# A change to a kernel

A Trainium2 kernel in raw Bass. Each change is traced through the code before it is run; then its result is given, and at the end why.

## The inputs

The reference program's inputs, by name, type and shape:

~~~text
L0_attn_x: float32 [4, 256, 256]
L0_attn_Wq: float32 [128, 256]
L0_attn_Wk: float32 [128, 256]
L0_attn_Wv: float32 [256, 256]
L0_attn_Wog: float32 [256, 256]
L0_attn_Wig: float32 [8, 256]
L0_attn_big: float32 [8]
L0_attn_Wfg: float32 [8, 256]
L0_attn_bfg: float32 [8]
L0_attn_gamma: float32 [8, 32]
L0_attn_Wout: float32 [256, 256]
L0_ffn_router_w: float32 [16, 256]
L0_ffn_expert_bias: float32 [16]
L0_ffn_gate_proj: float32 [16, 256, 224]
L0_ffn_up_proj: float32 [16, 256, 224]
L0_ffn_down_proj: float32 [16, 224, 256]
L1_attn_Wq: float32 [128, 256]
L1_attn_Wk: float32 [128, 256]
L1_attn_Wkg1: float32 [16, 256]
L1_attn_Wkg2: float32 [128, 16]
L1_attn_bkg2: float32 [128]
L1_attn_Wv: float32 [256, 256]
L1_attn_Wg: float32 [256, 256]
L1_attn_bg: float32 [256]
L1_attn_Wo: float32 [256, 256]
L1_ffn_gate_weight: float32 [32, 256]
L1_ffn_gate_up_proj: float32 [32, 192, 256]
L1_ffn_down_proj: float32 [32, 256, 96]
L1_ffn_layer_alpha: float32 []
~~~

## The kernel

This version passes the check below. Parts that the changes do not touch are left out, as marked.

~~~python
import itertools
from contextlib import ExitStack
import concourse.bass as bass
from concourse import mybir
ALU = mybir.AluOpType
ACT = mybir.ActivationFunctionType
F32 = mybir.dt.float32
F32R = mybir.dt.float32r
BF16 = mybir.dt.bfloat16
U32 = mybir.dt.uint32
I32 = mybir.dt.int32
AX_X = mybir.AxisListType.X
P = 128
BANK = 512
def build_kernel(nc, a, out):
    B, S, D = a["x"].shape
    T = B * S
    NT = T // P
    KD = D // P
    TB = S // P
    HALF = NT // 2
    NH0 = 8
    DV0 = D // NH0
    DQ0 = P // NH0
    CAP = 15.0
    EPS_M = 1e-6
    NH1 = 16
    DV1 = D // NH1
    DK1 = P // NH1
    GATE_NORM = 16.0
    KSCALE = 128.0 ** -0.5
    EPS_G = 1e-5
    EPS_LN = 1e-5
    TAU = 0.05
    E0, I0 = a["gateup0"].shape[0], a["gateup0"].shape[2] // 2
    PAIR, QUAD = 2, 4
    E1, I1 = a["gateup1"].shape[0] * QUAD, a["gateup1"].shape[2] // 2 // QUAD
    V0, O0, Q0, K0, IG0, FG0 = 0, D, 2 * D, 2 * D + P, 2 * D + 2 * P, 2 * D + 2 * P + 32
    W0C = FG0 + 32
    V1, G1, Q1, K1, Z1 = 0, D, 2 * D, 2 * D + P, 2 * D + 2 * P
    W1C = Z1 + P
    with ExitStack() as ctx:
        def sb(name, shape, dt=F32):
            return ctx.enter_context(nc.sbuf_tensor(name, shape, dt))
        def sem(name):
            return ctx.enter_context(nc.semaphore(name))
        PS = ctx.enter_context(nc.psum_tensor("PS", [P, 8, BANK], F32))
        def bank(n):
# ... lines 49 to 54 stand in the diff
        ident = sb("ident", [P, P])
        identb = sb("identb", [P, P], BF16)
        futb = sb("futb", [P, P], BF16)
        zb = sb("zb", [P, BANK], BF16)
        head_masks = sb("head_masks", [P, 4])
        gate_b = sb("gate_b", [P, 2])
        gate_bs = sb("gate_bs", [P, 2])
        gamma = sb("gamma", [P, KD])
        bias_r0 = sb("bias_r0", [P, E0])
        alpha = sb("alpha", [P, 1])
        bkg = sb("bkg", [P, 1])
        bg = sb("bg", [1, D])
        wkg2 = sb("wkg2", [16, P])
        iota_e = sb("iota_e", [P, E1])
        first8 = sb("first8", [P, 8])
        sums = sb("sums", [P, E0 + E1 + NH1])
        wr_sum = sums[:, 0:E0 + E1]
        head_sum = sums[:, E0 + E1:E0 + E1 + NH1]
        block2 = sb("block2", [P, 2, 2 * NH1])
        sel0 = sb("sel0", [P, B * NH0], F32R)
        rep1 = sb("rep1", [P, 8, P], F32R)
        earlier = sb("earlier", [P, P], BF16)
# ... lines 77 to 84 stand in the diff
        XL = sb("XL", [P, KD, T], F32R)
        HTH, HTL = XH, XL
        OGATE = sb("OGATE", [P, NT, D])
        HC = sb("HC", [P, NT, D])
        QT = sb("QT", [P, T])
        LT = QT[0:2 * (E0 + E1), :]
        VXC = NT * NH0 * (DV0 + 1)
        FA_WORDS = KD * T + KD * W0C + VXC + DV0 + 2 * T + KD * D + 2 * BANK
        SQ = sb("SQ", [P, 4, D])
        FA = sb("FA", [P, FA_WORDS])
        at = 0
        def take(n):
            nonlocal at
            at += n
            return FA[:, at - n:at]
        XT = take(KD * T).rearrange("p (k t) -> p k t", k=KD)
        W0T = take(KD * W0C).rearrange("p (k n) -> p k n", k=KD)
        VXF = take(VXC + DV0)
        VX = VXF[:, 0:VXC].rearrange("p (t h v) -> p t h v", t=NT, h=NH0)
        KTE = take(T)
        KTO = take(T)
        AOT = take(2 * BANK).rearrange("p (n c) -> p n c", n=2)
        WO0T = take(KD * D).rearrange("p (k n) -> p k n", k=KD)
        at = 0
        DEC = take(T)
        KT = take(T)
        STATE = take(2 * T).rearrange("p (s t) -> p s t", s=2)
        QS = take(2 * T).rearrange("p (s t) -> p s t", s=2)
        OT = take(KD * T).rearrange("p (k t) -> p k t", k=KD)
        GLA_WORDS = at
        packed_at = FA[:, 0:NT * E0 * TOP0].rearrange("p (t e k) -> p t e k", t=NT, e=E0)
        packed_sum = FA[:, 512:512 + NT * TOP0]
        packed_off = FA[:, 576:576 + E0]
        passed = FA[0:1, 1024:1024 + TABLE * E0].rearrange("p (i e) -> p i e", i=TABLE)
# ... lines 119 to 127 stand in the diff
        MD = 2 * D
        SLOT = 2 * MG + 2 * MD
        EW3 = sb("EW3", [P, 2 * SLOT + max(2 * KD * W0C, 2 * KD * T)], F32R)
        RA = EW3[:, 2 * SLOT:]
        W3 = EW3[:, 0:3 * SLOT].rearrange("p (s c) -> p s c", s=3)
        W0H = RA[:, 0:KD * W0C].rearrange("p (k n) -> p k n", k=KD)
        W0L = RA[:, KD * W0C:2 * KD * W0C].rearrange("p (k n) -> p k n", k=KD)
        VTH = RA[:, 0:KD * T].rearrange("p (k t) -> p k t", k=KD)
        VTL = RA[:, KD * T:2 * KD * T].rearrange("p (k t) -> p k t", k=KD)
        DR = D + E0
        WO0H = sb("WO0H", [P, KD, DR], F32R)
        WO0L = sb("WO0L", [P, KD, DR], F32R)
        W1T = XB[:, :, :].rearrange("p t d -> p (t d)")[:, 0:KD * W1C].rearrange("p (k n) -> p k n", k=KD)
        W1H = sb("W1H", [P, KD, W1C], F32R)
        W1L = sb("W1L", [P, KD, W1C], F32R)
        WO1T = HC[:, 0:KD, :]
        WO1H = sb("WO1H", [P, KD, D], F32R)
        WO1L = sb("WO1L", [P, KD, D], F32R)
        WRT = sb("WRT", [P, KD, E0 + E1])
        WRC = E0 + E1
        WRS = sb("WRS", [P, KD, 2 * WRC], F32R)
        GI = sb("GI", [P, S])
        GF = sb("GF", [P, S])
        slots_f = GI[:, 0:NT * TOP0]
        ranked = GF[:, 0:HALF * E0 * TOP0].rearrange("p (t e k) -> p t e k", t=HALF, e=E0)
        etiles, elast, efirst = [GI[:, NT * TOP0 + n * E0:NT * TOP0 + (n + 1) * E0] for n in range(3)]
        NL = sb("NL", [P, S])
        AS = sb("AS", [P, S])
        MX = sb("MX", [P, S])
        rolled = NL[:, 0:P]
        NMH = sb("NMH", [P, S], F32R)
        NML = sb("NML", [P, S])
# ... lines 160 to 178 left out
        EQ = sb("EQ", [P, NT, E1])
# ... lines 180 to 183 left out
        slots, packed = [tix[:].rearrange("p t k -> p (t k)")[:, c:c + NT * TOP0] for c in (0, NT * TOP0)]
# ... lines 185 to 191 left out
        round_mark = sb("round_mark", [P, 3])
# ... lines 193 to 224 left out
        packed_ready = sem("packed_ready")
# ... lines 226 to 273 left out
        gu_done = sem("gu_done")
        sil_done = sem("sil_done")
        h_ready = sem("h_ready")
        ht_done = sem("ht_done")
        hhi_done = sem("hhi_done")
        hlo_done = sem("hlo_done")
        dn_done = sem("dn_done")
        g_mm = sem("g_mm")
        g_read = sem("g_read")
        kg_abs = sem("kg_abs")
        kg_ln = sem("kg_ln")
        kg_log_sigmoid = sem("kg_log_sigmoid")
        dec_ready = sem("dec_ready")
        z_ready = sem("z_ready")
        vt_mm = sem("vt_mm")
        vt_hi = sem("vt_hi")
        vt_lo = sem("vt_lo")
        og_mm = sem("og_mm")
        og_silu = sem("og_silu")
        vr_mm = sem("vr_mm")
        d1_done = sem("d1_done")
        s_done = sem("s_done")
        qs_done = sem("qs_done")
        qs_last = sem("qs_last")
        o_mm = sem("o_mm")
        qs_used = sem("qs_used")
        zero_set = sem("zero_set")
        xg_zero = sem("xg_zero")
        mask_ready = sem("mask_ready")
        rank_mm = sem("rank_mm")
        slots_ready = sem("slots_ready")
        tables_ready = sem("tables_ready")
# ... lines 306 to 312 stand in the diff
        sx_lo = sem("sx_lo")
        sgu_done = sem("sgu_done")
        ssil_done = sem("ssil_done")
        sh_ready = sem("sh_ready")
        sht_done = sem("sht_done")
        shh_done = sem("shh_done")
        shl_done = sem("shl_done")
# ... lines 320 to 325 stand in the diff
            def link(self, ins):
                ins.then_inc(self.s, 1)
                self.n += 1
                self.eng.wait_ge(self.s, self.n)
            def mark(self, ins):
                ins.then_inc(self.s, 1)
                self.n += 1
                return self.n
            def need(self, n):
                self.eng.wait_ge(self.s, n)
        def y_bank(t):
            return bank((2, 3, 4, 5, 6, 7, 0, 1)[t])
        def col(ap, n):
            return ap.unsqueeze(2).broadcast_to([P, ap.shape[1], n])
        def wait_past(eng, s, count):
            if not isinstance(count, int) or count > 0:
                eng.wait_ge(s, count)
        def wait_x(eng, n, t):
            before = (n - 1) * (NT // 2)
            if t // 2 % 2:
                eng.wait_ge(x_act, NT + before + 2 * (t // 4) + t % 2 + 1)
            else:
                eng.wait_ge(x_dve, before + 2 * (t // 4) + t % 2 + 1)
        class Moe:
            def __init__(self, n, E, I, pair, parts, chunks, top):
                self.n, self.E, self.I, self.pair, self.parts = n, E // (pair * parts), I * pair, pair, parts
                self.group = pair * parts
                self.top = top
                self.units = NT
                self.total = self.E * self.units
                self.body = 2 * self.units
                self.IC = chunks
                self.IP = self.I * parts // chunks
# ... lines 359 to 366 left out
            def buffers(self, par):
# ... lines 368 to 374 left out
                else:
                    g = [FA[:, 0:n], RA[:, 0:n], RA[:, n:2 * n]]
                    d = [FA[:, GLA_WORDS:GLA_WORDS + self.dcols], RA[:, 2 * n:2 * n + self.dcols],
# ... lines 378 to 420 left out
        def _(sp):
            sp.dma_start(XT, a["xT"].rearrange("(k p) t -> p k t", p=P)).then_inc(ld_xt, 16)
            sp.dma_start(W0T, a["w0T"].rearrange("(k p) n -> p k n", p=P)).then_inc(ld_w0, 16)
            consts = [(ident[:], a["ident"]), (identb[:], a["identb"]), (futb[:], a["futb"]),
                      (head_masks[:], a["head_masks"]), (gate_b[:], a["gate_b"]), (gamma[:], a["gamma"]),
                      (bias_r0[:], a["bias_r0"]), (alpha[:], a["alpha"]), (bkg[:], a["bkg"]), (bg[:], a["bg"]),
# ... lines 427 to 435 left out
            def load_expert(m, e, par, free_at):
# ... lines 437 to 440 left out
                sp.dma_start(land_g.rearrange("p (k c) -> p k c", k=KD),
                             gate_up[bass.ds(e, 1)].rearrange("o (k p) i -> p (o k) i", p=P)
                             ).then_inc(ld_exp[par], 16)
                sp.dma_start(land_d.rearrange("p (c d) -> p c d", d=D),
                             src[bass.ds(e, 1)].rearrange("o (c p) d -> p (o c) d", p=m.IP)
# ... lines 446 to 459 left out
        def _(pool):
# ... lines 461 to 471 left out
            ch.link(pool.memset(round_mark[:], 0.0))
# ... lines 473 to 483 left out
            def split_expert(m, par, loaded, free_at, ordinal):
# ... lines 485 to 487 left out
                pool.tensor_tensor(round_mark[:, 0:1], round_mark[:, 1:2], round_mark[:, 2:3], ALU.add)
# ... lines 489 to 498 left out
            for e in range(3):
                if e == 2:
                    pool.wait_ge(vo_mm, NT)
                split_expert(m, e, loads * (e // 2 + 1), None, e)
            pool.tensor_tensor(round_mark[:, 0:1], round_mark[:, 1:2], round_mark[:, 2:3], ALU.add).then_inc(gu_split, 3)
            ch.n += 6
            for t in range(NT):
                pool.wait_ge(hc_ready, t + 1)
                pool.tensor_tensor(OGATE[:, t, :], OGATE[:, t, :], HC[:, t, :], ALU.mult).then_inc(og_ready, 1)
            split(BGH, BGL, bg[:]).then_inc(w_split, 1)
            chained = ch.n - 6
            pool.wait_ge(xg_zero, 16)
            for t in range(NT):
                if t % HALF == 0:
                    pool.wait_ge(slots_ready, t // HALF + 1)
                pool.wait_ge(x_act, t + 1)
                for k in range(TOP0):
                    n = t * TOP0 + k
                    pool.indirect_dma_start(
                        out=xg, out_offset=bass.IndirectOffsetOnAxis(ap=slots[:, n:n + 1], axis=0),
                        in_=XB[:, t, :], in_offset=None).then_inc(scattered, 16)
            pool.wait_ge(tables_ready, 1)
            for e in range(3, m.E):
                free_at = pool.value_load(tiles_to[0:1, e - 3:e - 2], min_val=1, max_val=SLOT_TILES)
                g, gh, gl, d, dh, dl = m.slot(e)
                pool.wait_ge(ld_exp[e % 2], loads * (e // 2 + 1))
                pool.wait_ge(sgu_done, free_at)
                pool.tensor_tensor(round_mark[:, 0:1], round_mark[:, 1:2], round_mark[:, 2:3], ALU.add)
                pool.tensor_scalar(gh, g, 1.0, 0.0, ALU.mult, ALU.add).then_inc(pool_chain, 1)
                pool.wait_ge(pool_chain, chained + 2 * e + 1)
                pool.tensor_tensor(gl, g, gh.bitcast(F32), ALU.subtract).then_inc(gu_split, 1)
                pool.wait_ge(tiles_done, free_at)
                pool.tensor_tensor(round_mark[:, 0:1], round_mark[:, 1:2], round_mark[:, 2:3], ALU.add)
# ... lines 532 to 548 stand in the diff
            pool.wait_ge(q_ready, 4)
            g, gh, gl, d, dh, dl = m.buffers(0)
            done = chained + 2 * EB[1]
            for v in range(DV1):
                pool.wait_ge(s_done, v + 1)
                if v >= 2:
                    pool.wait_ge(qs_used, v - 1)
                c = slice(BANK if v == DV1 - 1 else 0, T)
                pool.tensor_tensor(QS[:, v % 2, c], STATE[:, v % 2, c], QT[:, c], ALU.mult).then_inc(qs_done, 1)
                if v == 1:
                    pool.wait_ge(ld_exp[0], had + loads)
                    pool.tensor_scalar(gh, g, 1.0, 0.0, ALU.mult, ALU.add).then_inc(pool_chain, 1)
                if v == 3:
                    pool.tensor_scalar(dh, d, 1.0, 0.0, ALU.mult, ALU.add).then_inc(pool_chain, 1)
                if v in (5, 7):
                    pool.wait_ge(pool_chain, done + 1)
                    c = slice((v - 5) // 2 * m.gcols // 2, (v - 3) // 2 * m.gcols // 2)
                    pool.tensor_tensor(gl[:, c], g[:, c], gh[:, c].bitcast(F32), ALU.subtract)
                if v == 9:
                    pool.wait_ge(pool_chain, done + 2)
                    pool.tensor_tensor(dl, d, dh.bitcast(F32), ALU.subtract).then_inc(exp_split, 1)
            pool.wait_ge(weights_ready, 2)
            split_expert(m, 1, had + loads, None, EB[1] + 1)
            with pool.Fori(1, m.E // 2) as i:
                for par in range(2):
                    split_expert(m, par, i * loads + (had + loads),
                                 i * m.body + (UB[1] + (par + 1) * m.units - m.body), i * 2 + (EB[1] + par))
        @block.scalar
        def _(act):
            ch = Counter(act, act_chain)
            warmed = itertools.count()
            def warm(func):
                c = next(warmed)
                act.activation(act_scratch[:, c:c + 1], ident[:, 0:1], func)
            act.wait_ge(ld_xt, 16)
            for k in range(KD):
                act.activation(XH[:, k, :], XT[:, k, :], ACT.Copy).then_inc(xt_hi, 1)
            act.wait_ge(v_centred, 1)
            act.activation(W0H[:, :, V0:V0 + D], W0T[:, :, V0:V0 + D], ACT.Copy).then_inc(w0v_hi, 1)
            act.wait_ge(gate_bias, 1)
            act.wait_ge(gate_mm, 1)
            act.activation(GI[:], bank(0)[:, 0:S], ACT.Tanh, bias=gate_bs[:, 0:1], scale=1.0 / CAP).then_inc(tanh_done, 1)
            act.wait_ge(zero_set, 1)
# ... lines 592 to 597 stand in the diff
            act.wait_ge(qk_mm, 2)
            for hf in range(2):
                act.activation(QT[:, hf * BANK:(hf + 1) * BANK], bank(2 + hf), ACT.Copy).then_inc(q_ready, 1)
            act.wait_ge(ones_set, 1)
            for t in range(NT):
                act.wait_ge(vo_mm, t + 1)
                act.activation(VX[:, t, :, 0:DV0], bank(6 + t % 2)[:, 0:D].rearrange("p (h v) -> p h v", h=NH0), ACT.Copy)
                act.activation(OGATE[:, t, :], bank(6 + t % 2)[:, D:2 * D], ACT.Sigmoid).then_inc(vo_done, 1)
            act.wait_ge(nl_ready, 1)
            act.activation(NL[:], NL[:], ACT.Exp).then_inc(floor_ready, 1)
            act.wait_ge(at_ready, 1)
            def square(t):
                act.wait_ge(hc_ready, t + 1)
                if t >= 4:
                    act.wait_ge(sq_read, t - 3)
                act.activation(SQ[:, t % 4, :], HC[:, t, :], ACT.Square).then_inc(sq_done, 1)
            def turned_hi(p):
                act.wait_ge(tp_done, p + 1)
                act.activation(HTH[:, :, 2 * p * P:(2 * p + 2) * P], bank(p % 2).rearrange("p (k c) -> p k c", k=KD), ACT.Copy
                               ).then_inc(hi_done, 1)
            def half_x(f):
                for t in range(f * HALF, (f + 1) * HALF):
                    act.wait_ge(lg_ready, t + 1)
                    act.activation(XB[:, t, :], y_bank(t)[:, 0:D], ACT.Identity, bias=nb[:, t:t + 1],
                                   scale=rstd[:, t:t + 1]).then_inc(x_act, 1)
            def half_rstd(f):
                tiles = slice(f * HALF, (f + 1) * HALF)
                act.wait_ge(ln_var, f + 1)
                act.activation(rstd[:, tiles], rv[:, tiles], ACT.Sqrt).then_inc(ln_rstd, 1)
            for u in range((B + 1) * NH0):
                b, h = u // NH0, u % NH0
                if b < B:
                    act.wait_ge(r_ready, u + 1)
# ... lines 631 to 667 left out
                        act.activation(dst[:, t, :], bank(4 + t // 2)[:, (t % 2) * D:(t % 2 + 1) * D], ACT.Identity,
                                       bias=nb[:, t:t + 1], scale=rstd[:, t:t + 1]).then_inc(x_act, 1)
                warm(ACT.Exp)
            def evacuate_logits():
                act.wait_ge(rt_mm, 1)
                act.activation(LT[:, 0:BANK], bank(0)[0:2 * WRC, :], ACT.Copy).then_inc(lt_read, 1)
            def router_exp(n, E):
                act.wait_ge(rt_max, n + 1)
                act.activation(PR[:, :, 0:E], LG[:, :, 0:E], ACT.Exp).then_inc(rt_exp, 1)
                warm(ACT.Silu)
            def moe_act(m):
                IP, I = m.IP, m.I
                def silu(pos, u, j):
                    s, q = (pos * m.parts + j) % 2, m.part(u, j)
                    act.wait_ge(gu_done, q + 1)
                    wait_past(act, h_ready, q - 1)
                    act.activation(SIL[:, s, 0:I], bank(s)[:, 0:I], ACT.Silu).then_inc(sil_done, 1)
                def hi(pos, u):
                    s = pos % 2
                    act.wait_ge(ht_done, u + 1)
                    wait_past(act, dn_done, u - 1)
                    act.activation(EHH[0:IP, s, 0:m.IC * P], bank(2 + s)[0:IP, 0:m.IC * P], ACT.Copy).then_inc(hhi_done, 1)
                run_units(act, m, silu, [(hi, 1)])
            room = xg.rearrange("(n p) d -> n p d", p=P)
            rows = {}
            row_regs = [act.alloc_register(f"row{j}") for j in range(ROWS_AT_ONCE)]
            def load_tile(i):
                if i % ROWS_AT_ONCE == 0:
                    act.load(row_regs, tile_rows[0:1, i:i + ROWS_AT_ONCE])
                    for j, reg in enumerate(row_regs):
                        rows[i + j] = act.snap(reg, min_val=0, max_val=E0 * NT - 1)
                act.dma_start(XG[:, i % 4, :], room[bass.ds(rows[i], 1)].rearrange("o p d -> p (o d)")
# ... lines 700 to 705 stand in the diff
                def tokens_hi(i):
                    act.wait_ge(sx_tp, i + 1)
                    c = slice((i % 8) * P, (i % 8 + 1) * P)
                    act.activation(XH[:, :, c], bank(2 + i % 2)[:, 0:D].rearrange("p (k c) -> p k c", k=KD), ACT.Copy
                                   ).then_inc(sx_hi, 1)
                act.wait_ge(tables_ready, 1)
                act.wait_ge(scattered, 16 * NT * TOP0)
                for i in range(3):
                    load_tile(i)
                tokens_hi(0)
                for i in range(N + 3):
                    if i + 1 < N:
                        tokens_hi(i + 1)
                    if i + 3 < N:
                        if i >= 1:
                            act.wait_ge(sx_tp, i)
                        load_tile(i + 3)
                    if i < N:
                        act.wait_ge(sgu_done, i + 1)
                        if i >= 2:
                            act.wait_ge(sh_ready, i - 1)
                        act.activation(SIL[:, i % 2, 0:I], bank(i % 2)[:, 0:I], ACT.Silu).then_inc(ssil_done, 1)
                    if 0 <= i - 1 < N:
                        v = i - 1
                        act.wait_ge(sht_done, v + 1)
                        if v >= 2:
                            act.wait_ge(tiles_done, v - 1)
                        act.activation(EHH[0:IP, v % 2, 0:IC * P], bank(4 + v % 2)[0:IP, 0:IC * P], ACT.Copy
                                       ).then_inc(shh_done, 1)
                    if 0 <= i - 3 < N:
                        store_tile(i - 3)
                    if 0 <= i - 2 < N:
                        v = i - 2
                        act.wait_ge(tiles_done, v + 1)
                        if v >= 4:
                            act.wait_ge(yg_st[v % 4], 16 * (v // 4))
                        act.activation(YO[:, v % 4, :], bank(6 + v % 2)[:, 0:D], ACT.Copy).then_inc(y_evac, 1)
            def layernorm_pairs(dst, hi):
                warm(ACT.Sqrt)
                for p in range(NT // 2):
# ... lines 746 to 748 left out
                    if p % 2:
                        act.wait_ge(ln_bias, LN_BASE[1] + p + 1)
                        for t in (2 * p, 2 * p + 1):
                            act.activation(dst[:, t, :], XB[:, t, :], ACT.Identity, bias=nb[:, t:t + 1],
# ... lines 753 to 767 left out
            act.activation(t3[:, :, 0:TOP0], t1[:, :, 0:TOP0], ACT.Exp).then_inc(rt_exp, 1)
# ... lines 769 to 809 left out
            layernorm(2, XB)
# ... lines 811 to 816 left out
        def _(dve):
            ch = Counter(dve, dve_chain)
            dve.memset(zb[:], 0.0).then_inc(zb_set, 1)
            dve.memset(EQ[:], 0.0).then_inc(zero_set, 1)
# ... lines 821 to 892 left out
            def early_guess():
                dve.wait_ge(sq_read, HALF)
                ch.link(dve.tensor_scalar(early, early, NH0 / D, EPS_M, ALU.mult, ALU.add))
                ch.link(dve.tensor_scalar(early_scale.bitcast(I32), early.bitcast(I32), -0.5, 1597463007.0, ALU.mult, ALU.add))
# ... lines 897 to 943 left out
            def half_picks(f):
# ... lines 945 to 953 left out
                shape = [P, HALF, E0, TOP0]
                with nc.allow_low_precision(reason="the picks are zero or one"):
                    ch.link(dve.tensor_tensor(picks[:, tiles], iota_e[:, 0:E0].unsqueeze(1).unsqueeze(3).broadcast_to(shape),
                                              tif[:, tiles, 0:TOP0].unsqueeze(2).broadcast_to(shape), ALU.is_equal))
                    dve.tensor_reduce(chosen[:, f * HALF * E0:(f + 1) * HALF * E0].rearrange("p (t e) -> p t e", t=HALF),
                                      picks[:, tiles], AX_X, ALU.add).then_inc(mask_ready, 1)
            def half_slots(f):
                n, shape = HALF * TOP0, [P, HALF, E0, TOP0]
                dve.wait_ge(rank_mm, f + 1)
                ranks = bank(2 + f)[:, 0:HALF * E0].rearrange("p (t e) -> p t e", t=HALF)
                ch.link(dve.tensor_tensor(ranked, picks[:, f * HALF:(f + 1) * HALF], ranks.unsqueeze(3).broadcast_to(shape),
# ... lines 965 to 968 left out
            def dispatch_constants():
                dve.memset(onesb, 1.0)
                dve.tensor_scalar(room_first, iota_e[0:1, 0:E0], float(T), None, ALU.mult)
# ... lines 972 to 974 left out
                ch.link(dve.tensor_scalar(tile_no[:, E1:TABLE], iota_e[0:1, 0:TABLE - E1], float(E1), None, ALU.add))
# ... lines 976 to 1093 left out
            def route1():
# ... lines 1095 to 1098 left out
                f8 = first8[:].unsqueeze(1).broadcast_to([P, NT, 8])
# ... lines 1100 to 1107 left out
            def combine(m, i):
# ... lines 1109 to 1115 left out
                each = lambda x: x[:, :, 0:k].unsqueeze(2).broadcast_to(shape)
                eq = EQ[:].rearrange("p t e -> p (t e)")[:, 0:NT * (e1 - e0) * k].rearrange(
# ... lines 1118 to 1120 left out
                if i % 3 == 0:
                    ins = dve.tensor_tensor(eq, iota_e[:, e0:e1].unsqueeze(1).unsqueeze(3).broadcast_to(shape),
# ... lines 1123 to 1129 left out
            def moe_dve(m):
                I, IP = m.I, m.IP
                W = I // m.pair
                def gate_up(pos, u, part):
# ... lines 1134 to 1138 left out
                    for j in range(m.pair):
# ... lines 1140 to 1142 left out
                        else:
                            round_ = (u - (UB[m.n] + pos)) // m.units
                            c = CW[:, t, bass.ds(round_ * m.group + e, 1)]
# ... lines 1146 to 1153 left out
                    c = slice(0, m.IC * P)
                    dve.tensor_tensor(EHL[0:IP, s, c], bank(2 + s)[0:IP, c], EHH[0:IP, s, c].bitcast(F32),
                                      ALU.subtract).then_inc(hlo_done, 1)
                run_units(dve, m, gate_up, [(lo, 1)], lambda slot: combine(m, 3 + slot))
                ch.need(combined[0])
            def tile_tables():
                counts = bank(3)[:, HALF * E0:(HALF + 1) * E0]
                big = float(1 << 23)
                ch.link(dve.tensor_scalar(etiles, counts, 63.25, 1.0 / P, ALU.add, ALU.mult))
                ch.link(dve.tensor_scalar(etiles, etiles, big, None, ALU.add))
                ch.link(dve.tensor_scalar(etiles, etiles, -big, 1.0, ALU.add, ALU.max))
                ch.link(dve.tensor_tensor_scan(elast, etiles, etiles, 0.0, ALU.add, ALU.max))
                dve.tensor_tensor(efirst, elast, etiles, ALU.subtract)
                shape = [1, TABLE, E0]
                dve.wait_ge(w_split, 5)
                dve.tensor_scalar(room_left, etiles[0:1, :], -1.0, float(NT), ALU.mult, ALU.add)
                ch.link(dve.tensor_tensor(passed, elast[0:1, :].unsqueeze(1).broadcast_to(shape),
                                          tile_no[:].unsqueeze(2).broadcast_to(shape), ALU.is_le))
                dve.tensor_reduce(tile_no_f, passed, AX_X, ALU.add)
                ch.link(dve.tensor_copy(tiles_to, elast[0:1, :]))
                ch.link(dve.tensor_scalar(tile_needs, tile_no_f, E0 - 1.0, 1.0, ALU.min, ALU.add))
                ch.link(dve.tensor_tensor(passed, passed, room_left.unsqueeze(1).broadcast_to(shape), ALU.mult))
                ch.link(dve.tensor_reduce(row_f, passed, AX_X, ALU.add))
                ch.link(dve.tensor_tensor(row_f, row_f, tile_no[:], ALU.add))
                dve.tensor_scalar(tile_rows, row_f, E0 * NT - 1.0, None, ALU.min).then_inc(tables_ready, 1)
            def pack_slots():
                shape = [P, NT, E0, TOP0]
                ch.link(dve.scalar_tensor_tensor(out=packed_off, in0=iota_e[:, 0:E0], scalar=-float(NT), in1=efirst,
                                                 op0=ALU.mult, op1=ALU.add))
                ch.link(dve.tensor_scalar(packed_off, packed_off, float(P), None, ALU.mult))
                ch.link(dve.tensor_tensor(packed_at, picks,
                                          packed_off.unsqueeze(1).unsqueeze(3).broadcast_to(shape), ALU.mult))
# ... lines 1186 to 1192 stand in the diff
                    dve.wait_ge(sx_hi, i + 1)
                    c = slice((i % 8) * P, (i % 8 + 1) * P)
                    dve.tensor_tensor(XL[:, :, c], bank(2 + i % 2)[:, 0:D].rearrange("p (k c) -> p k c", k=KD),
                                      XH[:, :, c].bitcast(F32), ALU.subtract).then_inc(sx_lo, 1)
                tokens_lo(0)
                for i in range(N + 1):
                    if i + 1 < N:
                        tokens_lo(i + 1)
                    if i < N:
                        dve.wait_ge(ssil_done, i + 1)
                        if i >= 2:
                            dve.wait_ge(sht_done, i - 1)
                        dve.tensor_tensor(HH[:, i % 2, 0:I], SIL[:, i % 2, 0:I], bank(i % 2)[:, I:2 * I], ALU.mult
                                          ).then_inc(sh_ready, 1)
                    if i >= 1:
                        v = i - 1
                        dve.wait_ge(shh_done, v + 1)
                        dve.tensor_tensor(EHL[0:IP, v % 2, 0:IC * P], bank(4 + v % 2)[0:IP, 0:IC * P],
                                          EHH[0:IP, v % 2, 0:IC * P].bitcast(F32), ALU.subtract).then_inc(shl_done, 1)
            def combine_tokens(dst, lo, hi):
# ... lines 1213 to 1221 stand in the diff
                                ins.then_inc(back_used, 1)
                            else:
                                ch.link(ins)
                        dve.wait_ge(back_used, t + 1)
                        stats = ch.mark(dve.bn_stats(st[:, t, :], XB[:, t, :]))
                    ch.need(stats)
                    for t in (2 * p, 2 * p + 1):
                        ins = dve.bn_aggr(mv[:, t, :], st[:, t, :])
                    ch.link(ins)
                    ch.link(dve.tensor_scalar(rv[:, two], mv[:, two, 1], EPS_LN, None, ALU.add))
                    dve.reciprocal(rv[:, two], rv[:, two]).then_inc(ln_var, 1)
                    dve.wait_ge(ln_rstd, LN_BASE[1] + p + 1)
                    dve.scalar_tensor_tensor(out=nb[:, two], in0=mv[:, two, 0], scalar=-1.0, in1=rstd[:, two],
                                             op0=ALU.mult, op1=ALU.mult).then_inc(ln_bias, 1)
                    if p % 2 == 0:
                        for t in (2 * p, 2 * p + 1):
                            dve.tensor_scalar(dst[:, t, :], XB[:, t, :], mv[:, t, 0:1], rstd[:, t:t + 1], ALU.subtract,
                                              ALU.mult).then_inc(x_dve, 1)
                    dve.wait_ge(hi_done, NT // 2 + p + 1)
                    ap = lambda x: x[:, :, p * 2 * P:(p + 1) * 2 * P].rearrange("p k (t c) -> p t k c", t=2)
                    for t in range(2):
                        ins = dve.tensor_tensor(ap(lo)[:, t], bank(p).rearrange("p (t k c) -> p t k c", t=2, k=KD)[:, t],
                                                ap(hi).bitcast(F32)[:, t], ALU.subtract)
                    ins.then_inc(lo_done, 1)
            dve.wait_ge(slots_ready, 2)
            dve.tensor_tensor(t1[:, :, 0:TOP0], top[:, :, 0:TOP0], top[:, :, 0:1].broadcast_to([P, NT, TOP0]),
                              ALU.subtract).then_inc(rt_max, 1)
            tile_tables()
            pack_slots()
            dve.wait_ge(rt_exp, 1)
            normalise(t2, t3, TOP0, None).then_inc(weights_ready, 1)
            dve.wait_ge(weights_ready, 1)
            sparse_dve()
            combine_tokens(XA, XL, XH)
            for hf in range(2):
                dve.wait_ge(g_mm, 3 + hf)
                dve.tensor_scalar(KG[:, hf * BANK:(hf + 1) * BANK], bank(6 + hf), bkg[:, 0:1], None,
                                  ALU.add).then_inc(g_read, 1)
            halves = [slice(hf * BANK, (hf + 1) * BANK) for hf in range(2)]
            for hf in range(2):
                dve.wait_ge(g_read, hf + 1)
                kg = KG[:, halves[hf]]
                dve.scalar_tensor_tensor(out=KGL[:, halves[hf]], in0=kg, scalar=-1.0, in1=kg, op0=ALU.mult,
                                         op1=ALU.max).then_inc(kg_abs, 1)
            def value_lo(k, b0):
                for hf in range(2):
                    dve.wait_ge(vt_hi, 2 * k + hf + 1)
                    c = slice(hf * BANK, (hf + 1) * BANK)
                    dve.tensor_tensor(VTL[:, k, c], bank(b0 + hf), VTH[:, k, c].bitcast(F32), ALU.subtract
                                      ).then_inc(vt_lo, 1)
            value_lo(0, 0)
            for hf in range(2):
                dve.wait_ge(kg_ln, hf + 1)
                kg = KG[:, halves[hf]]
                dve.scalar_tensor_tensor(out=kg, in0=kg, scalar=0.0, in1=KGL[:, halves[hf]], op0=ALU.min,
                                         op1=ALU.subtract).then_inc(kg_log_sigmoid, 1)
            def kv_product(v):
                dve.wait_ge(vr_mm, v + 1)
                dve.tensor_tensor(spread_v(v), KT, spread_v(v), ALU.mult).then_inc(d1_done, 1)
            spread_v = lambda v: PS[:, 2 * (v % 2):2 * (v % 2) + 2, :].rearrange("p k c -> p (k c)")
            dve.wait_ge(k_ready, 4)
            kv_product(0)
            dve.wait_ge(dec_ready, 2)
            ch.link(dve.memset(DEC.rearrange("p (b s) -> p b s", b=B)[:, :, 0:1], 0.0))
            for v in range(DV1):
                if v > 0:
                    kv_product(v)
                if v == LATE_VALUES_AT:
                    value_lo(1, 6)
                dve.wait_ge(d1_done, v + 1)
                if v >= 2:
                    dve.wait_ge(qs_done, v - 1)
                dve.tensor_tensor_scan(STATE[:, v % 2, :], DEC, spread_v(v), 0.0, ALU.mult, ALU.add
                                       ).then_inc(s_done, 1)
            for c in range(2):
                dve.tensor_copy(rolled[:, c * 64:(c + 1) * 64], ident[:, (1 - c) * 64:(2 - c) * 64])
            dve.wait_ge(s_done, DV1)
            dve.wait_ge(qs_used, DV1 - 2)
            dve.tensor_tensor(QS[:, (DV1 - 1) % 2, 0:BANK], STATE[:, (DV1 - 1) % 2, 0:BANK], QT[:, 0:BANK], ALU.mult
                              ).then_inc(qs_last, 1)
            dve.wait_ge(qs_used, DV1)
            ch.link(dve.tensor_copy(OT[:, 1, BANK:2 * BANK], bank(7)))
            dve.tensor_tensor(OSQ[1][:, BANK:2 * BANK], OT[:, 1, BANK:2 * BANK], OT[:, 1, BANK:2 * BANK], ALU.mult
                              ).then_inc(osq_dve, 1)
            dve.wait_ge(osq_sum, 1)
            head_var(1, NH1, EPS_G, bank(5)[:, 0:NT * NH1].rearrange("p (t h) -> p t h", t=NT))
            for p in range(NT // 2):
                dve.wait_ge(o_mm, p + 1)
                o = bank(p).rearrange("p (t v h) -> p t h v", t=2, v=DV1)
                for t in range(2):
                    ins = dve.tensor_tensor(OGATE[:, 2 * p + t, :].rearrange("p (h v) -> p h v", h=NH1), o[:, t],
                                            OGATE[:, 2 * p + t, :].rearrange("p (h v) -> p h v", h=NH1), ALU.mult)
                    ins.then_inc(og_ready, 1)
            apply_rstd(1, NH1)
            lo_parts(2, HTL, HTH)
            layernorm(2, XB, y_done, lambda p: NT + 2 * p + 2)
            lo_parts(3, XL, XH)
            softmax(1, E1)
            route1()
# ... lines 1321 to 1328 left out
        def _(pe):
# ... lines 1330 to 1374 left out
            def decays(u):
# ... lines 1376 to 1379 left out
                sel = sel0[:, n:n + 1].broadcast_to([P, P])
                pe.matmul(r[:, 0:3 * P], sel, NMD[:], start=True, stop=False, skip_group_check=True)
                own = r.rearrange("p (n c) -> p n c", c=P)[:, 0:3:2, :]
                pe.matmul(own, identb[:], futb[:].unsqueeze(1).broadcast_to([P, 2, P]), start=False, stop=True,
# ... lines 1384 to 1423 left out
            def fold_products():
# ... lines 1425 to 1428 left out
                one = VXF[:, DV0:DV0 + 1].broadcast_to([P, P])
# ... lines 1430 to 1452 left out
            def ranks(f):
# ... lines 1454 to 1458 left out
                taken = lambda t: chosen[:, t * E0:(t + 1) * E0].unsqueeze(1)
                pe.matmul(out[:, 0:HALF * E0], earlier[:], chosen[:, first * E0:(first + HALF) * E0], start=True, stop=False,
                          skip_group_check=True)
                for t in range(first + HALF - 1 + more):
                    at = max(t + 1 - first, 0)
                    n = HALF + more - at
                    pe.matmul(tiles(at, n), onesb, taken(t).broadcast_to([P, n, E0]), start=False, stop=False,
                              skip_group_check=True)
                pe.matmul(tiles(0, HALF), onesb[0:1, :], room_first.unsqueeze(1).broadcast_to([1, HALF, E0]), start=False,
# ... lines 1468 to 1534 left out
            def moe_pe(m):
                I, IP, IC = m.I, m.IP, m.IC
                base = UB[m.n]
                residual(XB)
# ... lines 1539 to 1567 left out
            def sparse_pe():
                m, N = MOES[0], SLOT_TILES
# ... lines 1570 to 1578 left out
                def look_up(i):
                    needs[i] = pe.value_load(tile_needs[0:1, i:i + 1], min_val=1, max_val=m.E)
                    pars[i] = (needs[i] + 2) % 3
                def gate_up(i):
# ... lines 1583 to 1586 left out
                    wh, wl = [W3[:, bass.ds(pars[i], 1), c:c + MG].rearrange("p o (k c) -> p (o k) c", k=KD)
# ... lines 1588 to 1596 left out
                def down(i):
# ... lines 1598 to 1602 left out
                    dh, dl = [W3[0:IP, bass.ds(pars[i], 1), c:c + MD].rearrange("p o (c d) -> p (o c) d", c=IC)
# ... lines 1604 to 1676 left out
            def output_gate(t):
# ... lines 1678 to 1685 left out
                if t % 2:
                    for part in (BGH, BGL):
                        ins = pe.matmul(b, rep1[0:1, 0, 0:1].broadcast_to([1, P]),
                                        part.unsqueeze(1).broadcast_to([1, 2, D]), start=False, stop=True,
# ... lines 1690 to 1736 left out
            transposes(3, XB, lambda t: wait_x(pe, 2, t))
            router(3, E0, E1)
            moe_pe(MOES[1])
def kernel(**inputs):
# ... lines 1741 to 1744 left out
    B, S, D = g["L0_attn_x"].shape
    P = 128
# ... lines 1747 to 1772 left out
    def rowsof(v):
        return np.ascontiguousarray(np.broadcast_to(v, (P,) + v.shape))
    wv1 = g["L1_attn_Wv"].reshape(NH1, DV1, D).transpose(1, 0, 2).reshape(D, D)
    arrays = {
        "x": g["L0_attn_x"],
        "xT": g["L0_attn_x"].reshape(B * S, D).T,
        "w0T": np.concatenate([g["L0_attn_Wv"], g["L0_attn_Wog"], g["L0_attn_Wq"], g["L0_attn_Wk"],
                               np.tile(g["L0_attn_Wig"], (4, 1)), np.tile(g["L0_attn_Wfg"], (4, 1))]).T,
        "wo0T": g["L0_attn_Wout"].T,
        "w1T": np.concatenate([wv1, g["L1_attn_Wg"], g["L1_attn_Wq"], g["L1_attn_Wk"],
                               np.tile(g["L1_attn_Wkg1"], (8, 1))]).T,
        "wo1T": g["L1_attn_Wo"].T,
        "wrT": np.concatenate([g["L0_ffn_router_w"], g["L1_ffn_gate_weight"]]).T,
        "gate_b": np.stack([np.tile(g["L0_attn_big"], P // NH0), np.tile(g["L0_attn_bfg"], P // NH0)], 1),
        "gamma": g["L0_attn_gamma"].reshape(D // P, P).T,
# ... lines 1788 to 1790 left out
        "bg": g["L1_attn_bg"].reshape(1, D),
        "wkg2T": g["L1_attn_Wkg2"].T,
# ... lines 1793 to 1817 left out
~~~

## The check

Each version is built for the chip and then run in the instruction-level simulator with its race detector on. The run must end, and the outputs must be finite and agree with the reference within bounds. A version can fail by a data race, a semaphore race, a deadlock, NaN or inf, wrong values, a read of memory that it has not written, or a refusal by the build. The simulator fills memory that was never written with NaN and refuses most reads of bytes that still belong to an earlier tile. The race detector takes semaphore waits and drains, with what follows from them, as order. Queue order serves between TensorE's matmuls and transposes, except in the row-tile case below; on another engine it does not order a compute instruction's write after an earlier compute instruction's read, whatever the distance. It also counts as data races, when nothing orders them, two engines on one PSUM bank and 32-partition quadrant, reads included; two matmuls from different row tiles of one tiling mode into one bank and quadrant; and two Pool instructions in which different Q7 cores both read or both write the same 16 partitions, the cores being counted from each operand's start partition. A wait on an engine's compute instruction covers its earlier compute instructions. Most reads of SBUF or PSUM bytes last written under another tensor's name are refused, padding included.

## Change 1, to the kernel above

~~~diff
--- before.py
+++ after.py
@@ -49,6 +49,7 @@
             return PS[:, n, :]
         TOP0 = 4
         SLOT_TILES = (T * TOP0 - E0) // P + E0
+        FEWEST = T * TOP0 // P
         TABLE = 48
         xg = nc.dram_tensor("xg", (E0 * T, D), F32).ap()
         yg = nc.dram_tensor("yg", (SLOT_TILES * P, D), F32).ap()
@@ -77,8 +78,8 @@
         tile_no = sb("tile_no", [1, TABLE])
         chosen, onesb = zb[:, 0:NT * E0], zb[:, NT * E0:NT * E0 + P]
         room_first = zb[0:1, NT * E0 + P:NT * E0 + P + E0]
-        tile_needs, tiles_to, tile_rows = [bg[:, c:c + n].bitcast(I32)
-                                           for c, n in ((0, TABLE), (TABLE, E0), (TABLE + E0, TABLE))]
+        tile_needs, tiles_to, tile_rows, stores_to = [
+            bg[:, c:c + n].bitcast(I32) for c, n in ((0, TABLE), (TABLE, E0), (TABLE + E0, TABLE), (2 * TABLE + E0, 2))]
         XA = sb("XA", [P, NT, D])
         XB = sb("XB", [P, NT, D])
         XH = sb("XH", [P, KD, T], F32R)
@@ -119,9 +120,10 @@
         tile_no_f = FA[0:1, 1024 + TABLE * E0:1024 + TABLE * E0 + TABLE]
         room_left = FA[0:1, 1856:1856 + E0]
         row_f = FA[0:1, 1920:1920 + TABLE]
+        fours = FA[0:1, 1984:1985]
         XG = FA[:, 2048:3072].rearrange("p (s d) -> p s d", s=4)
         YO = FA[:, 3072:4096].rearrange("p (s d) -> p s d", s=4)
-        GT = FA[:, 4096:4096 + 20 * D].rearrange("p (s d) -> p s d", s=20)
+        BACK = [FA[:, c:c + 4 * D].rearrange("p (s d) -> p s d", s=4) for c in (4096, 5120, 6144, 7168, 8192, 0, 1024)]
         OSQ = [SQ[:].rearrange("p a d -> p (a d)"), QS[:, 0, :]]
         KG, KGL = OT[:, 0, :], OT[:, 1, :]
         MG = KD * 2 * I0
@@ -306,7 +308,7 @@
         scattered = sem("scattered")
         xg_ld = [sem(f"xg_ld{i}") for i in range(4)]
         yg_st = [sem(f"yg_st{i}") for i in range(4)]
-        back_ld = [sem(f"back_ld{i}") for i in range(5)]
+        back_ld = [sem(f"back_ld{i}") for i in range(len(BACK))]
         gu_split = sem("gu_split")
         sx_tp = sem("sx_tp")
         sx_hi = sem("sx_hi")
@@ -320,6 +322,8 @@
         tiles_done = sem("tiles_done")
         y_evac = sem("y_evac")
         back_used = sem("back_used")
+        stored_to = sem("stored_to")
+        yg_zero = sem("yg_zero")
         class Counter:
             def __init__(self, eng, s):
                 self.eng, self.s, self.n = eng, s, 0
@@ -532,17 +536,23 @@
                 pool.tensor_scalar(dh, d, 1.0, 0.0, ALU.mult, ALU.add).then_inc(pool_chain, 1)
                 pool.wait_ge(pool_chain, chained + 2 * e + 2)
                 pool.tensor_tensor(dl, d, dh.bitcast(F32), ALU.subtract).then_inc(exp_split, 1)
+            pool.wait_ge(packed_ready, 1)
+            most = [16 * len(range(r, SLOT_TILES, 4)) for r in (0, 3)]
+            stores = [pool.value_load(stores_to[0:1, n:n + 1], min_val=16, max_val=most[n]) for n in range(2)]
             for r in range(4):
-                pool.wait_ge(yg_st[r], 16 * len(range(r, SLOT_TILES, 4)))
-            pool.wait_ge(packed_ready, 1)
+                pool.wait_ge(yg_st[r], stores[r // 3])
+                pool.tensor_tensor(round_mark[:, 0:1], round_mark[:, 1:2], round_mark[:, 2:3], ALU.add
+                                   ).then_inc(stored_to, 1)
+                pool.wait_ge(stored_to, r + 1)
             for t in range(NT):
-                if t >= 5:
-                    pool.wait_ge(back_used, t - 4)
+                if t >= len(BACK):
+                    pool.wait_ge(back_used, t - len(BACK) + 1)
                 for k in range(TOP0):
                     n = t * TOP0 + k
                     pool.indirect_dma_start(
-                        out=GT[:, n % 20, :], out_offset=None, in_=yg,
-                        in_offset=bass.IndirectOffsetOnAxis(ap=packed[:, n:n + 1], axis=0)).then_inc(back_ld[t % 5], 16)
+                        out=BACK[t % len(BACK)][:, k, :], out_offset=None, in_=yg,
+                        in_offset=bass.IndirectOffsetOnAxis(ap=packed[:, n:n + 1], axis=0)
+                        ).then_inc(back_ld[t % len(BACK)], 16)
             m = MOES[1]
             had = loads * (EB[1] // 2)
             pool.wait_ge(tiles_done, SLOT_TILES)
@@ -592,6 +602,9 @@
             act.dma_start(xg.rearrange("(n p) d -> p n d", p=P),
                           EQ[:].rearrange("p t e -> p (t e)").unsqueeze(1).broadcast_to([P, E0 * NT, D])
                           ).then_inc(xg_zero, 16)
+            act.dma_start(yg[FEWEST * P:, :].rearrange("(n p) d -> p n d", p=P),
+                          EQ[:].rearrange("p t e -> p (t e)").unsqueeze(1).broadcast_to([P, SLOT_TILES - FEWEST, D])
+                          ).then_inc(yg_zero, 16)
             ch.link(act.activation(GF[:], bank(1)[:, 0:S], ACT.Tanh, bias=gate_bs[:, 1:2], scale=1.0 / CAP))
             ch.link(act.activation(GF[:], GF[:], ACT.Exp, scale=-CAP))
             act.activation(GF[:], GF[:], ACT.Ln, bias=1.0).then_inc(soft_done, 1)
@@ -700,6 +713,8 @@
                               ).then_inc(xg_ld[i % 4], 16)
             def store_tile(i):
                 act.wait_ge(y_evac, i + 1)
+                if i == FEWEST:
+                    act.wait_ge(yg_zero, 16)
                 act.dma_start(yg[i * P:(i + 1) * P, :], YO[:, i % 4, :]).then_inc(yg_st[i % 4], 16)
             def sparse_act():
                 I, IP, IC, N = MOES[0].I, MOES[0].IP, MOES[0].IC, SLOT_TILES
@@ -1186,7 +1201,15 @@
                 ch.link(dve.tensor_reduce(packed_sum.rearrange("p (t k) -> p t k", t=NT),
                                           packed_at.rearrange("p t e k -> p t k e"), AX_X, ALU.add))
                 ch.link(dve.tensor_tensor(packed_sum, packed_sum, slots_f, ALU.add))
-                dve.tensor_copy(packed, packed_sum).then_inc(packed_ready, 1)
+                dve.tensor_copy(packed, packed_sum)
+                last = elast[0:1, E0 - 1:E0]
+                big = float(1 << 23)
+                ch.link(dve.tensor_scalar(fours, last, 1.6, 0.25, ALU.add, ALU.mult))
+                ch.link(dve.tensor_scalar(fours, fours, big, None, ALU.add))
+                ch.link(dve.tensor_scalar(fours, fours, -big, 16.0, ALU.add, ALU.mult))
+                dve.tensor_copy(stores_to[:, 0:1], fours)
+                dve.tensor_scalar(stores_to[:, 1:2], fours, 16.0 * len(range(3, SLOT_TILES, 4)), None, ALU.min
+                                  ).then_inc(packed_ready, 1)
             def sparse_dve():
                 I, IP, IC, N = MOES[0].I, MOES[0].IP, MOES[0].IC, SLOT_TILES
                 def tokens_lo(i):
@@ -1213,9 +1236,9 @@
                 for p in range(NT // 2):
                     two = slice(2 * p, 2 * p + 2)
                     for t in (2 * p, 2 * p + 1):
-                        dve.wait_ge(back_ld[t % 5], 16 * TOP0 * (t // 5 + 1))
+                        dve.wait_ge(back_ld[t % len(BACK)], 16 * TOP0 * (t // len(BACK) + 1))
                         for k in range(TOP0):
-                            ins = dve.scalar_tensor_tensor(out=XB[:, t, :], in0=GT[:, (t * TOP0 + k) % 20, :],
+                            ins = dve.scalar_tensor_tensor(out=XB[:, t, :], in0=BACK[t % len(BACK)][:, k, :],
                                                            scalar=t2[:, t, k:k + 1], in1=XB[:, t, :], op0=ALU.mult,
                                                            op1=ALU.add)
                             if k == TOP0 - 1:
~~~

### Trace

1. Diff, in order.
- `FEWEST = T * TOP0 // P` is new.
- `stores_to` takes two words of `bg`.
- `fours` is FA word 1984.
- `GT` (20 slots from FA 4096) becomes `BACK`, seven groups of 4*D words, with FA 0 and 1024 new.
- `back_ld` grows to 7; semaphores `stored_to` and `yg_zero` are added.
- Pool waits `packed_ready`, loads two registers, waits `yg_st[r]` for register values with a marker each, then gathers into `BACK`.
- ACT adds a zeroing DMA over the tail of `yg` and a wait at `i == FEWEST`.
- DVE computes `stores_to`; `combine_tokens` reads `BACK`.

2. Sizes. `XG` is 1024 words for four slots, so D=256 and KD=2. `y_bank` has eight entries, so NT=8 and T=1024. `passed` ends before `room_left` at 1856, and `tile_no_f` is 48 words, which fits E0=16. Then SLOT_TILES = 4080//128+16 = 47 and FEWEST = 32. The zeroing DMA covers 15 tiles. The EQ view is 256 words, equal to D.

3. `stores_to` occupies `bg` words 112 and 113 of 256, beyond `tile_rows` (64..111). `tile_tables` waits `w_split` 5, as the printed code does before using this area, so the bytes can be overwritten. They are written by DVE under `bg` and read by Pool after `packed_ready`. Closed.

4. Is the count right? `last` is `elast[0:1, E0-1]`, the total tile count. (last+1.6)/4 rounded: 40 gives 10.4 → 10; 41 gives 10.65 → 11; 42 gives 10.9 → 11; 43 gives 11.15 → 11. That is ceil(last/4). Adding and removing 2^23 does the rounding, and multiplying by 16 gives 160 or 176. The maximum, 47, gives 192, and `most[0]` is 16*12. For r=3, range(3,47,4) has 11 members, so the min is 176 and `most[1]` agrees. `r // 3` selects 0,0,0,1. Each dependent `fours` operation is linked, and the last instruction carries `packed_ready`, which covers the unlinked copies to `packed` and `stores_to`. Closed.

5. Can the wait on `yg_st[r]` be met by a later store's partial increments? Before it writes YO for v>=4, ACT runs `act.wait_ge(yg_st[v % 4], 16 * (v // 4))`. So store v is issued only after store v-4 has fully landed. The multiple that Pool awaits therefore stands for complete stores. No semaphore race here.

6. Marker instructions. The r=0 write of `round_mark` follows the `pool_chain` wait for `dh`, which covers the previous marker. Each later one follows `wait_ge(stored_to, r + 1)`. The four waits end at 4, so they also cover Pool's last `dl` split before any gather writes FA.

7. BACK addresses. Groups 0..4 equal the old 4096..9215. FA_WORDS is 2048+1664+2112+32+2048+512+1024, which is 9440, so they fit. Groups 5 and 6 are 0..1023 and 1024..2047, over `packed_at`, `packed_sum`, `passed`, `row_f` and `fours`. All those reads are on DVE at or before the instruction that raises `packed_ready`, and Pool waits for it. XG (2048..3071) and YO (3072..4095) are not touched. Closed.

8. Gather counts. t=0..6 need no reuse wait. t=7 waits `back_used` 1, raised after DVE read group 0. DVE waits 16*4*1=64 for t=0..6 and 128 on `back_ld[0]` for t=7. Correct. DEC and KT later overlay groups 5 and 6. The ACT lines between the layer norm and their writes are partly left out, so nothing is concluded from them.

9. `yg` zero against stores: tile 32's store waits `yg_zero` 16, and ACT issues later stores after it. Tiles 0..31 are disjoint from the zeroed rows. EQ was set to zero before `act.wait_ge(zero_set, 1)`. The definition of `picks` is left out, so whether it shares EQ cannot be seen. The gathers name rows of real tiles only. Printed scatters into `xg` run together unordered, which suggests that the rows actually named are what counts. Whether the detector takes the whole `yg` as read, against stores still in flight, stays unsettled.

10. Waits removed. The old Pool loop waited for every store: 12, 12, 12 and 11 of them. What else depended on that? Stores read YO, FA 3072..4095. The GLA layout places `STATE = take(2 * T)` at FA 2048..4095, so `STATE[:, 1, :]` is exactly YO's range. DVE writes it with `tensor_tensor_scan(STATE[:, v % 2, :], ...)` at v=1. Formerly the chain was `yg_st` full → Pool gathers → `back_ld` → DVE.

11. The new chain, run with last = 40: `stores` is 160 for all r, covering tiles 0..39. ACT's own waits go on: v=44, 45, 46 wait 176 on slots 0, 1, 2 (tiles 40, 41, 42), and v=43 waits 160 on slot 3 (tile 39). Stores 43..46 then have no printed wait. With last 41..44, `stores` is 176, covering up to tile 43, and stores 44, 45, 46 remain. Only last >= 45 makes the waits total.

12. What is `last`? It is 32 full tiles' worth of picks plus rounding up per expert. Sixteen experts each lose about half a tile, so about 40. Reaching 45 would need nearly every count just above a multiple of 128. So stores 44..46, reading FA 3072..3839, are left unordered.

13. Does another path order them? `y_evac` counts YO writes, before the DMA. `tiles_done` comes from matmuls. ACT's later instructions follow the DMA's issue only, and the Trainium skill's DMA page says only the full completion semaphore shows that a DMA is done. Nothing printed after `sparse_act` waits on `yg_st`; ACT lines 769 to 809 are left out. So DVE's write of `STATE[:, 1, :]` has no order against these DMA reads of YO.

14. Ranking. Arithmetic, counts and slots hold. The write of STATE over YO while the last stores are unawaited is a missing order on any schedule with last <= 44. Actual timing would probably leave the values intact, but the race detector goes by semaphores. The gather beside late stores to `yg` is a second, weaker candidate of the same kind, and would be met earlier. The forecast is a data race.

Verdict before the run: it fails with a data race (chance of passing: 20 in 100).

### Result

The version failed with a data race.

~~~text
RaceCondition: Single-core race (core 0)
WRITE(FA) without proper synchronization with prior op READ(FA) that updates yg_st0 to 192, but this WRITE only waited on yg_st0 >= 176. The prior op is SDMA packets on HWDGE queue of Activation (qActDynamicHW) engines 0,1,2,3,4,5,6,7,8,9,10,11,12,13,14,15 (#93 on engine 0).
Prior Instruction I-2076 : ACT DMACopy wait:S[y_evac]>=45 out=[dt.float32@yg_set+1441792:[[256, 128], [1, 256]]] in=[dt.float32@FA_set+3072:[[9440, 128], [1, 256]]] queue=qActDynamicHW mode=Copy oob_is_err=True cce_op=AluOpType.bypass single_packet=False ant_dge_precooked=True  update:S[yg_st0]+=16
Current Instruction I-3667 : DVE TensorScalarPtr wait:S[d1_done]>=2 out=[dt.float32@FA_set+3072:[[9440, 128], [1, 1024]]] in=[dt.float32@FA_set:[[9440, 128], [1, 1024]], 0, dt.float32@PS_set+1024:[[4096, 128], [1, 1024]]] op0=AluOpType.mult reverse0=False op1=AluOpType.add reverse1=False apply_transpose=False is_tensor_scalar_addr=False is_scalar_tensor_tensor=True is_tensor_tensor_scan=True negate_second_output=False  update:S[s_done]++1
~~~

## Trying a fix

Steps 10 to 13 found it. Message: DVE's I-3667, the scan at v=1, overwrites FA 3072..4095 while store 44 (I-2076, `yg_st0` to 192, FA 3072) is known only to 176. Stores 45 and 46 share the gap; DVE needs the full counts.

~~~diff
--- before.py
+++ after.py
@@ -1315,4 +1315,7 @@
                 if v >= 2:
                     dve.wait_ge(qs_done, v - 1)
+                if v == 1:
+                    for r in range(4):
+                        dve.wait_ge(yg_st[r], 16 * len(range(r, SLOT_TILES, 4)))
                 dve.tensor_tensor_scan(STATE[:, v % 2, :], DEC, spread_v(v), 0.0, ALU.mult, ALU.add
                                        ).then_inc(s_done, 1)
~~~

Waits for 192, 192, 192 and 176 cover all 47 stores before the first write over YO, while the gathers keep their shorter waits. ACT issues every store without needing this scan, so no deadlock is expected, and the totals leave no increment uncounted. STATE slot 0 covers only XG. The remaining risk is a later hidden fault in left-out lines; the gathers beside late stores evidently passed before this message. Chance of passing: 88 in 100.

The patched version passed the check.

The run confirms that DVE's four waits close the reported fault and that no other one lay behind it in this check; the patched version was not run on a chip. It cures the fault: the full counts order all the stores' reads of `YO` before the scan. It gives up only the freedom of the scan at v=1 and what follows it to overlap the last stores; the gathers keep their shorter waits.

## Why change 1 failed

The rule, from the check's description: across engines, only waits, drains and what follows from them order accesses. Before the change, Pool's full counts on all four `yg_st` stood before the gathers, and `back_ld` carried that order to DVE.

Harm to results on a chip is not expected. Every store left out of the Pool wait has index at or above `last`, so its rows in `yg` are padding that no gather names.

The trace in hindsight. Steps 10 to 13 decided it: the removed waits, the `STATE` overlap and the missing order. Step 12, "So stores 44..46, reading FA 3072..3839": at its own `last` of about 40, stores 43..46 are unawaited, FA 3072..4095, as step 11 had it. Its 40 was an estimate; the message shows only at most 44. Step 14, "would be met earlier": the run reported `STATE`, and the patched version keeps the gathers beside late `yg` stores, so the check accepts them in this run; that settles step 9's doubt too. Steps 8, 9 and 13 met left-out lines.

To carry over. When a completion wait is shortened to the transfers whose results are needed, list also who later overwrites the source buffer of the remaining transfers, and find the wait that covers those reads.
